# A change to a kernel

A Trainium2 kernel in raw Bass. Each change is traced through the code before it is run; then its result is given, and at the end why.

## The inputs

From the reference program:

~~~python
kernel_name = 'mk_gnn_ffn_d2_gnn_r16_4bb171'
~~~

The reference program's inputs, by name, type and shape:

~~~text
x: float32 [6250, 256]
src: int32 [100000]
dst: int32 [100000]
edge_attr_4: float32 [100000, 4]
edge_weight: float32 [100000]
L0_gnn_W1: float32 [256, 512]
L0_gnn_b1: float32 [512]
L0_gnn_W2: float32 [512, 256]
L0_gnn_b2: float32 [256]
L0_ffn_router_w: float32 [8, 256]
L0_ffn_w1: float32 [8, 256, 256]
L0_ffn_b1: float32 [8, 256]
L0_ffn_w2: float32 [8, 256, 256]
L0_ffn_b2: float32 [8, 256]
L1_gnn_mlp_w: float32 [5, 512, 256]
L1_gnn_mlp_b: float32 [5, 256]
L1_gnn_ew1: float32 [5, 1, 128]
L1_gnn_ew2: float32 [5, 3, 128]
L1_gnn_bn_g: float32 [5, 256]
L1_gnn_bn_b: float32 [5, 256]
L1_ffn_W_gat: float32 [256, 16]
L1_ffn_att_src: float32 [4, 4]
L1_ffn_att_dst: float32 [4, 4]
L1_ffn_b_gat: float32 [16]
L1_ffn_ln_gamma: float32 [16]
L1_ffn_ln_beta: float32 [16]
L1_ffn_W1: float32 [4, 256, 512]
L1_ffn_b1: float32 [4, 512]
L1_ffn_W2: float32 [4, 512, 256]
L1_ffn_b2: float32 [4, 256]
L1_ffn_edge_index: int32 [2, 65536]
~~~

## The kernel

This version passes the check below. Parts that the changes do not touch are left out, as marked.

~~~python
from contextlib import ExitStack
import concourse.bass as bass
from concourse import mybir
F32 = mybir.dt.float32
I32 = mybir.dt.int32
BF16 = mybir.dt.bfloat16
ALU = mybir.AluOpType
ACT = mybir.ActivationFunctionType
AX = mybir.AxisListType
ds = bass.ds
P = 128
N, D = 6250, 256
NT = -(-N // P)
NP = NT * P
FB = D // P
# ... lines 16 to 19 left out
GT = 7
NG = NT // GT
GW = GT * P
HW = GW // 2
U = 4
S = 4
SU = S * U
AHEAD = SU - U
V = 8
LAYERS = 5
HEADS, XD = 4, 4
# ... lines 31 to 35 left out
START = 1
# ... lines 37 to 46 left out
    def __init__(self, eng, sem, base=0):
        self.eng, self.sem, self.n = eng, sem, base
    def __call__(self, ins, wait=True):
# ... lines 50 to 53 left out
def hold(eng):
    eng.nop(nofuse=True)
# ... lines 56 to 60 left out
    def sb(self, name, shape, dt=F32):
        return self.ctx.enter_context(self.nc.sbuf_tensor(f"{self.name}_{name}", shape, dt))[:]
    def ps(self, name, shape):
        return self.ctx.enter_context(self.nc.psum_tensor(f"{self.name}_{name}", shape, F32))[:]
    def sem(self, name, dma=False, pool_dma=False):
        handle = self.nc.alloc_semaphore(f"{self.name}_{name}")
        if not pool_dma:
            self.sems.append(handle)
        if not (dma or pool_dma):
            self.nc.sync.sem_inc(handle, START)
        return handle
class Sort:
    def __init__(self, sp, sh, parts, T, nchunks, key, rec, row, cw):
        self.sh, self.parts, self.T, self.nchunks = sh, parts, T, nchunks
# ... lines 75 to 83 left out
        self.after = sp.sb("after", [NT, nchunks])
        self.sums = sp.ps("sums", [P, 512])
        self.earlier, self.all = self.sums[:, 0:NT], self.sums[:, 64:64 + NT]
# ... lines 87 to 89 left out
        self.link, self.summed, self.turned = sp.sem("link"), sp.sem("summed"), sp.sem("turned")
        self.after_done, self.winsum, self.rows_done = sp.sem("after_done"), sp.sem("winsum"), sp.sem("rows_done")
    def dve(self, nc, dve):
        sh, parts = self.sh, self.parts
        link = Chain(dve, self.link)
# ... lines 95 to 100 left out
        before = link.n
# ... lines 102 to 112 left out
        link = Chain(dve, self.link, before + NT)
# ... lines 114 to 120 left out
        before = link.n
        def placed(w, n):
            done = before + w * 3
# ... lines 124 to 141 left out
        link = Chain(dve, self.link, before + NT * 3)
# ... lines 143 to 159 left out
    def pe(self, nc, pe):
        sh, parts = self.sh, self.parts
# ... lines 162 to 174 left out
        self.parts, self.T, self.row, self.rec, self.table, self.words = parts, T, row, rec, table, words
# ... lines 176 to 213 left out
class Gather:
    def __init__(self, sp, nchunks, edges, words, table, width, tracked=True, place=True):
# ... lines 216 to 218 left out
        self.rows = [sp.sb(f"rows{s}", [P, U, width]) for s in range(S)] if place else None
        self.ready = [sp.sem(f"ready{s}") for s in range(S)]
        self.here = [sp.sem(f"here{s}", pool_dma=True) for s in range(S)]
        self.used = sp.sem("used") if tracked else None
    def act_set(self, nc, act, it, i, s):
        act.wait_ge(self.used, START + it * SU + s * U)
        nodes = self.edges[:, ds(i * SU + s * U, U), 0].bitcast(I32)
        nc.scalar.copy(self.idx[s], nodes).then_inc(self.ready[s], 1)
    def pool_set(self, nc, pool, it, s):
        pool.wait_ge(self.ready[s], START + it + 1)
        hold(pool)
        for u in range(U):
            nc.gpsimd.indirect_dma_start(
                out=self.rows[s][:, u, :], out_offset=None, in_=self.table,
                in_offset=bass.IndirectOffsetOnAxis(ap=self.idx[s][:, u:u + 1], axis=0)).then_inc(self.here[s], 16)
class Aggregate:
    def __init__(self, sp, sh, g, edges, cw, agg, weighted, agge=None, place=True):
        self.sh, self.g, self.edges, self.cw, self.agg, self.weighted, self.agge = sh, g, edges, cw, agg, weighted, agge
# ... lines 237 to 243 left out
    def dve(self, nc, dve, it0, edge_terms):
        turns = self.g.turns
        def turn(i, last):
# ... lines 247 to 256 left out
    def _matrices(self, nc, dve, it, i, s, edge_terms):
        dve.wait_ge(self.g.used, START + it * SU + s * U)
# ... lines 259 to 267 left out
        if edge_terms:
            dve.wait_ge(self.g.here[s], it * (16 * U) + 16 * U)
# ... lines 270 to 272 left out
    def _sums(self, nc, dve, it, i, s, edge_terms):
        for u, w in enumerate(windows_of(nc, mybir.EngineType.DVE, self.cw, i * SU + s * U, U)):
            dve.wait_ge(self.g.used, START + it * SU + (s * U + u + 1 + AHEAD))
            dve.wait_ge(self.added[(u - 1) % U], START + it * S + s + (u > 0))
# ... lines 277 to 279 left out
            if edge_terms:
                dve.wait_ge(self.edge_added, START + it * SU + (s * U + u + U))
                te = self.agge[:, ds(w * P, P)]
                nc.vector.tensor_tensor(te, te, self.bank[u][0:4, D:D + P], ALU.add).then_inc(self.edge_added, 1)
    def pe_set(self, nc, pe, it, s, edge_terms):
        pe.wait_ge(self.hot_ready, START + it * S + (s + 1))
        pe.wait_ge(self.g.here[s], it * (16 * U) + 16 * U)
        for u in range(U):
            pe.wait_ge(self.added[u], START + it * S + s)
            if edge_terms:
                pe.wait_ge(self.edge_added, START + it * SU + (s * U + u + 1))
# ... lines 291 to 297 left out
def group_rows(table, g):
    return table[ds(g * GW, GW), :].rearrange("(t p) d -> p t d", p=P)
class Ffn:
    def __init__(self, sp, sh, tok, E, HB, w1, b1, w2, b2, func, share, base, out):
        self.sh, self.tok, self.E, self.HB, self.func, self.share = sh, tok, E, HB, func, share
# ... lines 303 to 311 left out
        self.loaded, self.pre_done = sp.sem("loaded", dma=True), sp.sem("pre_done")
# ... lines 313 to 315 left out
        self.base_here, self.link, self.stored = sp.sem("base_here", dma=True), sp.sem("link"), sp.sem("stored")
# ... lines 317 to 326 left out
    def sp(self, nc, sp):
        def group(g):
            sp.wait_ge(self.stored, START + g * 16)
            hold(sp)
            sp.dma_start(self.acc, group_rows(self.base, g)).then_inc(self.base_here, 16)
            for j in range(4):
                sp.wait_ge(self.y_used[j], START + (g + 1) * (self.E * len(range(j, GT, 4))))
                hold(sp)
        with sp.Fori(0, NG - 1) as g:
            group(g)
            sp.dma_start(group_rows(self.out, g), self.acc).then_inc(self.stored, 16)
        group(NG - 1)
        rows = self.out.shape[0] - (NG - 1) * GW
        whole, rest = rows // P, rows % P
        at = (NG - 1) * GW
        sp.dma_start(self.out[at:at + whole * P, :].rearrange("(t p) d -> p t d", p=P),
                     self.acc[:, 0:whole, :]).then_inc(self.stored, 16)
        if rest:
            sp.dma_start(self.out[at + whole * P:at + rows, :], self.acc[0:rest, whole, :]).then_inc(self.stored, 16)
        sp.wait_ge(self.stored, START + NG * 16 + (16 if rest else 0))
    def pe(self, nc, pe):
        E, HB = self.E, self.HB
# ... lines 349 to 389 left out
    def dve(self, nc, dve):
        E = self.E
        dve.wait_ge(self.loaded, self.LOADS)
        hold(dve)
        with dve.Fori(0, NG) as g:
            dve.wait_ge(self.base_here, (g + 1) * 16)
            for e in range(E):
                for s in range(GT):
# ... lines 398 to 402 left out
                    nc.vector.scalar_tensor_tensor(a, self.b2[:, e, :], share, a, ALU.mult,
                                                   ALU.add).then_inc(self.link, 1)
                    dve.wait_ge(self.link, START + (g * E + e) * GT + s + 1)
                    dve.wait_ge(self.y_done, START + (g * E + e + self.nh) * GT + s + 1)
                    nc.vector.scalar_tensor_tensor(a, self.y[j][:, 0:D], share, a, ALU.mult,
# ... lines 408 to 422 stand in the diff
        if tok is not None:
            self.slot = sp.sb("slot", [P, GT, D])
            self.copied = [sp.sem(f"copied{j}") for j in range(2)]
            self.slotted = sp.sem("slotted")
        if head is not None:
            self.M = head_out.shape[2]
            self.prod = sp.ps("prod", [P, 512])
            self.head_done, self.head_used = sp.sem("head_done"), sp.sem("head_used")
        if add is not None:
            self.raw = sp.sb("raw", [P, FB, GW])
# ... lines 433 to 472 stand in the diff
                ins = nc.vector.bn_aggr(self.mv[:, t, :], self.stats[:, t, :])
            link(ins)
# ... lines 475 to 489 stand in the diff
                dve.wait_ge(self.head_done, START + (g + 1) * GT)
# ... lines 491 to 496 stand in the diff
        with pe.Fori(0, NG) as g:
            if self.add is not None:
                pe.wait_ge(self.applied, START + g + 1)
                for t in range(GT):
                    j = t % 2
                    pe.wait_ge(self.added[j], START + g * (4 - j) + t // 2)
                    for f in range(FB):
                        ins = nc.tensor.transpose(self.turn[j][:, f * P:(f + 1) * P],
                                                  self.raw[:, f, t * P:(t + 1) * P], self.sh.ident)
# ... lines 506 to 514 left out
            for t in range(GT):
# ... lines 516 to 521 left out
                ins.then_inc(self.turned, 1)
# ... lines 523 to 526 left out
    def act(self, nc, act):
        with act.Fori(0, NG) as g:
# ... lines 529 to 536 left out
            for t in range(GT if self.tok is not None else 0):
                j = t % 2
                act.wait_ge(self.turned, START + g * GT + t + 1)
                if self.head is not None:
                    act.wait_ge(self.head_done, START + g * GT)
                    nc.scalar.copy(self.slot[:, t, :], self.turn[2 + j][:, 0:D]).then_inc(self.slotted, 1)
                nc.scalar.copy(self.tok[:, :, ds((g * GT + t) * P, P)],
                               self.turn[2 + j][:, 0:D].rearrange("p (f n) -> p f n", f=FB)).then_inc(self.copied[j], 1)
class Degree:
    COLS = 16
    def __init__(self, sp, sh, win, place, out):
        self.sh, self.win, self.place, self.out = sh, win, place, out
# ... lines 549 to 555 left out
        self.made, self.link = sp.sem("made"), sp.sem("link")
        self.counted = sp.sem("counted")
        self.some_done, self.root_done = sp.sem("some_done"), sp.sem("root_done")
        self.dinv_done, self.turned = sp.sem("dinv_done"), sp.sem("turned")
        self.stored = sp.sem("stored", dma=True)
    def dve(self, nc, dve):
        sh, n = self.sh, self.COLS
# ... lines 563 to 574 left out
        link = Chain(dve, self.link)
# ... lines 576 to 579 left out
        nc.vector.tensor_tensor(self.dinv, self.dinv, self.low, ALU.mult).then_inc(self.dinv_done, 1)
        dve.wait_ge(self.turned, START + 1)
        link(nc.vector.tensor_copy(sh.dinv_col, self.col))
    def pe(self, nc, pe):
# ... lines 584 to 597 left out
        nc.tensor.transpose(self.col, self.dinv, self.sh.ident[0:NT, 0:NT]).then_inc(self.turned, 1)
# ... lines 599 to 601 left out
    def sp(self, nc, sp):
        sp.wait_ge(self.dinv_done, START + 1)
        sp.dma_start(self.out, self.dinv).then_inc(self.stored, 16)
        sp.wait_ge(self.stored, 16)
class Layers:
    TILES = NP // HW
    LAST = N - (NP // HW - 1) * HW
    def __init__(self, sp, sh, scat, edges, cw, table, mlp_w, mlp_b, ew1, ew2, bn_g, bn_b):
        self.sh, self.scat, self.d, self.table = sh, scat, (mlp_w, mlp_b, ew1, ew2, bn_g, bn_b), table
# ... lines 611 to 613 left out
        both = FB * GW
        place = sp.sb("place", [P, S * U * TW])
        self.g.rows = [place[:, s * U * TW:(s + 1) * U * TW].rearrange("p (u w) -> p u w", u=U) for s in range(S)]
# ... lines 617 to 621 left out
        self.rows = hots[:, 0:GT * TW].rearrange("p (t w) -> p t w", t=GT)
        self.w, self.ew = sp.sb("w", [P, 2 * FB, D]), sp.sb("ew", [4, D])
        self.b, self.bn_g, self.bn_b = (sp.sb(n, [P, LAYERS * FB]) for n in ("b", "bn_g", "bn_b"))
        self.stats, self.mv = sp.sb("stats", [P, FB, self.TILES, 6]), sp.sb("mv", [P, FB, 2])
        self.rstd, self.part = sp.sb("rstd", [P, FB]), sp.sb("part", [P, FB])
        self.turn = [sp.ps(f"turn{j}", [P, 512]) for j in range(2)]
        self.edge = sp.ps("edge", [P, 2, 512])
        self.link, self.var_done, self.root_done = sp.sem("link"), sp.sem("var_done"), sp.sem("root_done")
        self.loaded, self.w_here = sp.sem("loaded", dma=True), sp.sem("w_here", dma=True)
        self.normed, self.back = sp.sem("normed"), sp.sem("back")
        self.turned = sp.sem("turned")
        self.row_done = [sp.sem(f"row_done{j}") for j in range(2)]
        self.stored, self.zeroed = [sp.sem(f"stored{n}") for n in range(2)], sp.sem("zeroed")
# ... lines 635 to 641 left out
    def groups(self, eng, group):
        with eng.Fori(0, NG // 2) as i:
            for j in range(2):
                group(i * 2 + j, j)
        group(NG - 1, 0)
    def sp(self, nc, sp):
        mlp_w, mlp_b, ew1, ew2, bn_g, bn_b = self.d
        for to, src in ((self.b, mlp_b), (self.bn_g, bn_g), (self.bn_b, bn_b)):
            sp.dma_start(to, src.rearrange("l (f p) -> p (l f)", p=P),
                         allow_slow_non_contiguous=True).then_inc(self.loaded, 16)
        def layer(l, first):
# ... lines 653 to 656 left out
            sp.dma_start(self.ew[0:3, P:D], ew2[ds(l, 1)].rearrange("l k d -> (l k) d")).then_inc(self.w_here, 16)
            with sp.Fori(0, NG) as g:
                it = l * NG + g
                for n, (t0, t1) in enumerate(self.PARTS):
# ... lines 661 to 663 left out
                    sp.dma_start(group_rows(self.table, g)[:, t0:t1, :],
                                 self.rows[:, t0:t1, :]).then_inc(self.stored[n], 16)
        self.each(sp, layer)
    PARTS = ((0, GT // 2 + 1), (GT // 2 + 1, GT))
    def act(self, nc, act):
        sh = self.sh
        act.wait_ge(self.loaded, 48)
        nc.scalar.sem_inc(self.relu_done, 1)
        def layer(l, first):
            act.wait_ge(self.bn_ready, START + l + 1)
            hold(act)
            def group(g, j):
                it = l * NG + g
                func = ACT.Identity if first else ACT.Relu
                act.wait_ge(self.turned, START + it * GT)
                hold(act)
                for f in range(FB):
                    ins = nc.scalar.activation(self.slot[j][:, f, :], sh.h[:, f, ds(g * GW, GW)], func,
                                               bias=sh.shift[:, f:f + 1], scale=sh.scale[:, f:f + 1])
                ins.then_inc(self.normed, 1)
                if not first:
                    for f in range(FB):
                        here = sh.h[:, f, ds(g * GW, GW)]
                        ins = nc.scalar.activation(here, here, func, bias=sh.shift[:, f:f + 1],
                                                   scale=sh.scale[:, f:f + 1])
                    ins.then_inc(self.back, 1)
# ... lines 690 to 704 left out
    def pool(self, nc, pool):
        def layer(l, first):
# ... lines 707 to 712 left out
            for n in range(2):
                pool.wait_ge(self.stored[n], START + (l + 1) * (NG * 16))
# ... lines 715 to 722 left out
    def pe(self, nc, pe):
        sh = self.sh
        nc.tensor.sem_inc(self.g.used, AHEAD)
        nc.tensor.sem_inc(self.a.edge_added, U)
        nc.tensor.sem_inc(self.turned, GT)
        nc.tensor.sem_inc(self.mixed, 1)
        def layer(l, first):
            def group(g, j):
                it = l * NG + g
                pe.wait_ge(self.normed, START + it + 1)
                for t in range(GT):
                    b = t % 2
                    pe.wait_ge(self.row_done[b], START + it * (4 - b) + t // 2)
                    for f in range(FB):
                        ins = nc.tensor.transpose(self.turn[b][:, f * P:(f + 1) * P],
                                                  self.slot[j][:, f, t * P:(t + 1) * P], sh.ident)
                    ins.then_inc(self.turned, 1)
# ... lines 740 to 749 left out
            else:
                pe.wait_ge(self.back, START + l * NG)
# ... lines 752 to 781 left out
    def dve(self, nc, dve):
        sh = self.sh
# ... lines 784 to 789 left out
        before = link0.n
        def layer(l, first):
            with dve.Fori(0, NG) as g:
                it = l * NG + g
                for n, (t0, t1) in enumerate(self.PARTS):
                    dve.wait_ge(self.stored[n], START + it * 16)
                    nc.vector.tensor_copy(self.rows[:, t0:t1, D:TW], sh.dinv_col[:, ds(g * GT + t0, t1 - t0)].rearrange(
                        "p (t o) -> p t o", o=1).to_broadcast([P, t1 - t0, TW - D]))
                    for t in range(t0, t1):
                        dve.wait_ge(self.turned, START + it * GT + (t + 1 + GT))
                        nc.vector.tensor_scalar(self.rows[:, t, 0:D], self.turn[t % 2][:, 0:D],
                                                sh.dinv_col[:, ds(g * GT + t, 1)], None,
                                                ALU.mult).then_inc(self.row_done[t % 2], 1)
            dve.wait_ge(self.zeroed, START + l + 2)
            for n in range(2):
                dve.wait_ge(self.stored[n], START + (l + 1) * (NG * 16))
# ... lines 806 to 842 left out
            nc.vector.tensor_scalar(self.rstd, self.mv[:, :, 1], BN_EPS, None, ALU.add).then_inc(self.var_done, 1)
# ... lines 844 to 847 left out
            nc.vector.tensor_tensor(sh.shift, self.bn_b[:, ds(l * FB, FB)], self.part,
                                    ALU.subtract).then_inc(self.bn_ready, 1)
# ... lines 850 to 858 left out
class Shares:
# ... lines 860 to 864 left out
    def dve(self, nc, dve, link):
        E = self.E
        wide = lambda x: x.rearrange("p (t o) -> p t o", o=1).to_broadcast([P, NT, E])
        link(nc.vector.tensor_reduce(self.most, self.v, AX.X, ALU.max))
        nc.vector.tensor_tensor(self.ex, self.v, wide(self.most), ALU.subtract).then_inc(self.low_done, 1)
# ... lines 870 to 883 left out
class Attention:
    def __init__(self, sp, sh, h16, table, edges, cw, share, d):
        self.sh, self.h16, self.table, self.edges, self.cw, self.d = sh, h16, table, edges, cw, d
# ... lines 887 to 889 left out
        self.all = sh.agg.rearrange("p f n -> p (f n)")[:, 0:NC2 * AW].rearrange("p (c w) -> p c w", w=AW)
# ... lines 891 to 893 left out
        self.node = sp.sb("node", [P, NT, 2 * HEADS])
        self.top, self.low = sp.sb("top", [P, NT, HEADS]), sp.sb("low", [P, NT, HEADS])
        self.sums = sp.sb("sums", [P, NT, AW])
        self.cold = [sp.sb(f"cold{s}", [P, U, P], BF16) for s in range(S)]
        self.off = sp.sb("off", [P, HEADS, P], BF16)
        self.diag = [sp.sb(f"diag{s}", [P, U, HEADS, P]) for s in range(S)]
        self.hot, self.turned = ([d.rearrange("p u a n -> p (u a n)").bitcast(BF16)[:, h * V * P:(h + 1) * V * P].rearrange(
# ... lines 901 to 906 stand in the diff
        self.node3 = sp.sb("node3", [P, NT, 3, 2 * HEADS], BF16)
        self.banks = [sp.ps(f"banks{h}", [P, U, 512]) for h in range(2)]
        self.pt, self.pn = self.banks[0][:, 0, :].bitcast(BF16), [self.banks[0][:, 2 + h, :] for h in range(2)]
        self.pd = [self.banks[1][:, h, :] for h in range(2)]
        self.loaded, self.stored = sp.sem("loaded", dma=True), sp.sem("stored", dma=True)
        names = ("link", "rows_ready", "kept", "diag_done", "cold_ready", "maxed", "hot2", "turn_done", "turn_kept",
                 "nodes_done", "z_done", "ex_done", "split", "pay_done", "paid", "summed")
        (self.link, self.rows_ready, self.kept, self.diag_done, self.cold_ready, self.maxed, self.hot2, self.turn_done,
         self.turn_kept, self.nodes_done, self.z_done, self.ex_done, self.split, self.pay_done, self.paid,
         self.summed) = (sp.sem(n) for n in names)
# ... lines 917 to 920 left out
    def sp(self, nc, sp):
        for n, src in enumerate(self.d):
            sp.dma_start(self.att[:, n, :], src.partition_broadcast(P)).then_inc(self.loaded, 16)
        sp.wait_ge(self.rows_ready, START + 1)
        hold(sp)
        sp.dma_start(self.table.rearrange("(t p) w -> p t w", p=P), self.row).then_inc(self.stored, 16)
    def pool(self, nc, pool):
        pool.wait_ge(self.stored, 16)
        hold(pool)
        with pool.Fori(0, self.turns) as i:
            for s in range(S):
                self.g.pool_set(nc, pool, i, s)
    def act(self, nc, act):
        sh = self.sh
        nodes = lambda c: self.edges[:, ds(c, U), 0].bitcast(I32)
        for s in range(S):
            nc.scalar.copy(self.g.idx[s], nodes(s * U)).then_inc(self.g.ready[s], 1)
        with act.Fori(0, self.turns) as i:
# ... lines 939 to 958 stand in the diff
        keep_turned(0, 0)
        self.steps(act, step)
        act.wait_ge(self.var_done, START + 1)
        nc.scalar.activation(self.top[:, :, 0], self.top[:, :, 0], ACT.Sqrt).then_inc(self.root_done, 1)
        self.gate.act(nc, act)
    def steps(self, eng, step):
        with eng.Fori(0, self.pairs - 1) as i:
# ... lines 966 to 968 left out
            step(self.pairs * 2 - 2 + h, h, h == 1)
    def pe(self, nc, pe):
        sh = self.sh
        nc.tensor.sem_inc(self.spread, S)
        with pe.Fori(0, self.turns) as i:
# ... lines 974 to 979 stand in the diff
                    nc.tensor.matmul(bank, sh.ones, self.diag[s][:, u].rearrange("p a n -> p (a n)"), start=True,
                                     stop=False)
                    ins = nc.tensor.matmul(bank, self.cold[s][:, u, :], self.off.rearrange("p a n -> p (a n)"),
                                           start=False, stop=True)
                ins.then_inc(self.spread, 1)
        def look_up(k, h):
            pe.wait_ge(self.hot2, START + k + 1)
            pe.wait_ge(self.turn_kept, START + k)
            for u in range(V):
                ins = nc.tensor.transpose(self.pt[:, u * P:(u + 1) * P], self.hot[h][:, u, :], self.ident)
            ins.then_inc(self.turn_done, 1)
            windows = windows_of(nc, mybir.EngineType.PE, self.cw, k * V, V)
# ... lines 992 to 1001 stand in the diff
            for u in range(V):
                for q in range(3):
                    ins = nc.tensor.matmul(self.pd[h][:, u * 32:u * 32 + AW], self.hot[h][:, u, :],
                                           self.pay3[h][:, q, u, :], start=(q == 0), stop=(q == 2))
            ins.then_inc(self.paid, 1)
        def step(k, h, last):
            if not last:
                look_up(k + 1, 1 - h)
            pay(k, h)
        pe.wait_ge(self.reduced, START + self.turns * S + 2)
        look_up(0, 0)
        self.steps(pe, step)
    def dve(self, nc, dve):
        sh = self.sh
        link = Chain(dve, self.link)
# ... lines 1017 to 1019 left out
        for n, to in ((0, self.row[:, :, 0:HEADS]), (1, self.node[:, :, 0:HEADS])):
            link(nc.vector.tensor_tensor(self.prod, self.h16, across(n), ALU.mult))
            link(nc.vector.tensor_reduce(to, by_head(self.prod), AX.X, ALU.add))
        nc.vector.tensor_copy(self.row[:, :, HEADS:AW], self.h16).then_inc(self.rows_ready, 1)
        for a in range(HEADS):
            link(nc.vector.tensor_scalar(self.off[:, a, :], sh.ident, -BIG, None, ALU.mult))
        link(nc.vector.memset(self.top, -3e38))
        link(nc.vector.memset(self.sums, 0.0))
        nc.vector.sem_inc(self.reduced, 2)
        def matrices(k, c, s):
            dve.wait_ge(self.spread, START + k + 1)
            hold(dve)
            for u in range(U):
# ... lines 1033 to 1038 stand in the diff
                if not (last and s == S - 1):
                    matrices(k + 1, c + U, (s + 1) % S)
                red = self.red[s % 2]
# ... lines 1042 to 1047 stand in the diff
                    dve.wait_ge(self.maxed, START + c + u)
# ... lines 1049 to 1054 stand in the diff
        dve.wait_ge(self.maxed, START + NC2)
        link(nc.vector.tensor_tensor(self.top, self.top, self.node[:, :, 0:HEADS], ALU.add))
        link(nc.vector.tensor_scalar(self.low, self.top, 0.2, None, ALU.mult))
        link(nc.vector.tensor_tensor(self.node[:, :, HEADS:2 * HEADS], self.top, self.low, ALU.max))
        node_rest = self.prod[:, :, 0:2 * HEADS]
        link(nc.vector.tensor_copy(self.ident, sh.ident))
        link(nc.vector.tensor_copy(self.node3[:, :, 0, :], self.node))
        link(nc.vector.tensor_tensor(node_rest, self.node, self.node3[:, :, 0, :], ALU.subtract))
        link(nc.vector.tensor_copy(self.node3[:, :, 1, :], node_rest))
        link(nc.vector.tensor_tensor(self.node3[:, :, 2, :], node_rest, self.node3[:, :, 1, :], ALU.subtract))
        dve.wait_ge(self.kept, START + NC2 // U)
# ... lines 1066 to 1074 left out
        def cut(k, h, part):
# ... lines 1076 to 1079 left out
            elif part == 1:
                nc.vector.tensor_tensor(rest, pay, pay3[:, 0], ALU.subtract).then_inc(self.split, 1)
            elif part == 2:
                nc.vector.tensor_copy(pay3[:, 1], rest).then_inc(self.split, 1)
            else:
                nc.vector.tensor_tensor(pay3[:, 2], rest, pay3[:, 1], ALU.subtract).then_inc(self.pay_done, 1)
        def add(k, h, last=False):
            windows = windows_of(nc, mybir.EngineType.DVE, self.cw, k * V, V)
            dve.wait_ge(self.paid, START + k + 1)
            hold(dve)
            for u, w in enumerate(windows):
                dve.wait_ge(self.summed, START + k * V + u)
                to = self.sums[:, ds(w, 1), :].rearrange("p o c -> p (o c)")
                nc.vector.tensor_tensor(to, to, self.pd[h][:, u * 32:u * 32 + AW], ALU.add).then_inc(self.summed, 1)
                if u < 4 and not last:
# ... lines 1095 to 1109 stand in the diff
            pay = self.pay[h][:, :, HEADS:AW].rearrange("p u (a x) -> p u a x", a=HEADS)
            ex = self.pay[h][:, :, 0:HEADS].rearrange("p u (a o) -> p u a o", o=1).to_broadcast([P, V, HEADS, XD])
            nc.vector.tensor_tensor(pay, rows[:, :, HEADS:AW].rearrange("p u (a x) -> p u a x", a=HEADS), ex,
                                    ALU.mult).then_inc(self.split, 1)
            if first:
# ... lines 1115 to 1127 left out
        dve.wait_ge(self.summed, START + NC2)
# ... lines 1129 to 1131 left out
        wide = self.low.rearrange("p t (a o) -> p t a o", o=1).to_broadcast([P, NT, HEADS, XD])
# ... lines 1133 to 1141 left out
        nc.vector.tensor_scalar(mean, mean, 1.0 / HX, LN_EPS, ALU.mult, ALU.add).then_inc(self.var_done, 1)
# ... lines 1143 to 1150 left out
class AddTurned:
    def __init__(self, sp, sh, table):
        self.sh, self.table = sh, table
        self.x = [sp.sb(f"x{j}", [P, D]) for j in range(2)]
        self.turn = [sp.ps(f"turn{j}", [P, 512]) for j in range(2)]
        self.here = [sp.sem(f"here{j}", dma=True) for j in range(2)]
        self.turned = [sp.sem(f"turned{j}") for j in range(2)]
# ... lines 1158 to 1163 left out
    def sp(self, nc, sp):
        def load(t, j, n):
            sp.wait_ge(self.turned[j], START + n)
            hold(sp)
            sp.dma_start(self.x[j], self.table[ds(t * P, P), :]).then_inc(self.here[j], 16)
        self.tiles(sp, load)
    def pe(self, nc, pe):
        def turn(t, j, n):
            pe.wait_ge(self.here[j], n * 16 + 16)
# ... lines 1173 to 1176 left out
            ins.then_inc(self.turned[j], 1)
        self.tiles(pe, turn)
    def dve(self, nc, dve):
        def add(t, j, n):
            dve.wait_ge(self.turned[j], START + n + 1)
# ... lines 1182 to 1185 left out
def program(nc, x, src, dst, edge_attr_4, edge_weight, L0_gnn_W1, L0_gnn_b1, L0_gnn_W2, L0_gnn_b2, L0_ffn_router_w,
# ... lines 1187 to 1189 left out
    table = lambda name, shape: nc.dram_tensor(name, shape, F32, kind="Internal").ap()
    x0, xn0, x1, both1, x2, x3 = (table(n, [NP, D]) for n in ("x0", "xn0", "x1", "both1", "x2", "x3"))
# ... lines 1192 to 1196 left out
    with ExitStack() as whole:
        sb = lambda name, shape, dt=F32: whole.enter_context(nc.sbuf_tensor(name, shape, dt))[:]
        sh = Shared()
        rows = sb("rows", [P, NP])
        cwC, cwD = rows[32:33, 0:NC1].bitcast(I32), rows[64:65, 0:NC2].bitcast(I32)
        sh.agge = rows[0:4, :]
        sh.h, sh.agg = sb("h", [P, FB, NP]), sb("agg", [P, FB, NP])
        sh.ident, sh.iota, sh.ones, sh.below = (sb(n, [P, P]) for n in ("ident", "iota", "ones", "below"))
        sh.wincol = sb("wincol", [P, NT])
        sh.scale, sh.shift, sh.dinv_col = sb("scale", [P, FB]), sb("shift", [P, FB]), sb("dinv_col", [P, NT])
# ... lines 1207 to 1225 left out
        sh.chunkrow = take(P, NC1)
# ... lines 1227 to 1240 left out
        def setup(space):
# ... lines 1242 to 1245 left out
            loaded, stored = sp_.sem("loaded", dma=True), sp_.sem("stored", dma=True)
            const, padded, recs, ready = (sp_.sem(n) for n in ("const", "padded", "recs", "ready"))
            cut1 = lambda a: a.rearrange("(p t) -> p t", p=E1P)
            with nc.Block() as block:
                @block.sync
                def _(sp):
                    sp.dma_start(src_sb, cut1(src)).then_inc(loaded, 16)
# ... lines 1253 to 1258 left out
                    sp.dma_start(x0[0:N, :], x).then_inc(stored, 16)
                    sp.wait_ge(padded, START + 4)
                    hold(sp)
                    sp.dma_start(x0[N:NP, :], zero).then_inc(stored, 16)
                    for pad, lst in zip(pads, (listA, listC, listD)):
                        sp.dma_start(lanes(lst), pad.rearrange("p c w -> p (c w)")).then_inc(stored, 16)
                    sp.wait_ge(stored, 5 * 16)
                    sp.wait_ge(recs, START + 1)
                @block.gpsimd
                def _(pool):
# ... lines 1269 to 1276 left out
                    nc.gpsimd.memset(sh.ident, 0.0).then_inc(const, 1)
# ... lines 1278 to 1291 left out
                def _(act):
# ... lines 1293 to 1296 left out
                    nc.scalar.copy(recC.bitcast(I32)[:, :, 0], src_sb)
                    nc.scalar.copy(recC[:, :, 2:6], attr_sb)
                    nc.scalar.copy(recD.bitcast(I32)[:, :, 0], from_sb).then_inc(recs, 1)
                @block.vector
                def _(dve):
                    dve.wait_ge(loaded, 6 * 16)
                    dve.wait_ge(ready, START + 1)
                    sort.dve(nc, dve)
                @block.tensor
                def _(pe):
# ... lines 1307 to 1313 stand in the diff
                deg = Degree(space("deg"), sh, sortC.win, recC[:, :, 1], dinv)
                sortD = Sort(space("sortD"), sh, P, E2T, NC2, to_sb, recD, rowD, cwD)
                with nc.Block() as block:
                    @block.sync
                    def _(sp):
                        norm.sp(nc, sp)
                        deg.sp(nc, sp)
                    @block.scalar
                    def _(act):
                        norm.act(nc, act)
# ... lines 1324 to 1339 left out
        def first_sums(space):
# ... lines 1341 to 1344 left out
            here, zeroed = sp_.sem("here", dma=True), sp_.sem("zeroed")
            with nc.Block() as block:
                @block.sync
                def _(sp):
                    sp.dma_start(edges.rearrange("p c w -> p (c w)"), lanes(listA)).then_inc(here, 16)
                @block.scalar
                def _(act):
                    act.wait_ge(here, 16)
# ... lines 1353 to 1362 left out
                def _(dve):
                    nc.vector.memset(sh.agg, 0.0).then_inc(zeroed, 1)
                    dve.wait_ge(zeroed, START + 1)
                    dve.wait_ge(here, 16)
# ... lines 1367 to 1389 left out
        def dense(space, ffn, pool_part=None, ones=None):
            with nc.Block() as block:
# ... lines 1392 to 1402 left out
                def _(dve):
                    if ones is not None:
                        tile, done = ones
                        nc.vector.memset(tile, 1.0).then_inc(done, 1)
                        dve.wait_ge(done, START + 1)
# ... lines 1408 to 1412 left out
        def first_ffn(space):
# ... lines 1414 to 1419 left out
            dense(space, ffn, lambda pool: scatC.pool(nc, pool, sum(PARTS_C[:1]), PARTS_C[1], False),
                  (share, sp_.sem("done")))
        def first_mixture(space):
            sp_ = space("mix")
            share = sp_.sb("share", [P, NT, XB])
            with ExitStack() as part:
# ... lines 1426 to 1428 left out
                norm = Norm(space2("norm"), sh, x1, both=both1, tok=sh.agg, head=head, head_out=logits)
                gate = Shares(space2("gate"), logits, XB, True, share)
                head_here, link, done = q.sem("head_here", dma=True), q.sem("link"), q.sem("done")
                with nc.Block() as block:
# ... lines 1433 to 1450 left out
                    def _(dve):
                        norm.dve(nc, dve)
                        dve.wait_ge(norm.head_used, START + NG)
# ... lines 1454 to 1460 left out
        def messages(space):
# ... lines 1462 to 1464 left out
            here = sp_.sem("here", dma=True)
            with ExitStack() as part:
                space2 = lambda n: Space(nc, part, sp_.sems, "msg_" + n)
                norm = Norm(space2("norm"), sh, x2, tok=sh.h)
                with nc.Block() as block:
                    @block.sync
                    def _(sp):
                        sp.dma_start(edges.rearrange("p c w -> p (c w)"), lanes(listC)).then_inc(here, 16)
                        sp.dma_start(sh.dinv_row, dinv.rearrange("t p -> (t p)").partition_broadcast(P)).then_inc(here, 16)
                        norm.sp(nc, sp)
                        sp.wait_ge(here, 32)
# ... lines 1476 to 1502 left out
        def last_mixture(space):
            sp_ = space("gat")
            share = sp_.sb("share", [P, NT, XD])
            with ExitStack() as part:
# ... lines 1507 to 1509 left out
                here = q.sem("here", dma=True)
                with ExitStack() as part1:
                    space3 = lambda n: Space(nc, part1, sp_.sems, "gat_" + n)
                    head = space3("head").sb("w", [P, FB, HX])
                    norm = Norm(space3("norm"), sh, x2, tok=sh.h, head=head, head_out=h16, add=sh.h, summed=x3)
                    with nc.Block() as block:
                        @block.sync
                        def _(sp):
                            sp.dma_start(head, L1_ffn_W_gat.rearrange("(f p) m -> p f m", p=P)).then_inc(here, 16)
                            sp.dma_start(edges[:, 0:NC2, :].rearrange("p c w -> p (c w)"),
                                         lanes(listD)).then_inc(here, 16)
                            norm.sp(nc, sp)
                            sp.wait_ge(here, 32)
# ... lines 1523 to 1581 left out
~~~

## The check

Each version is built for the chip and then run in the instruction-level simulator with its race detector on. The run must end, and the outputs must be finite and agree with the reference within bounds. A version can fail by a data race, a semaphore race, a deadlock, NaN or inf, wrong values, a read of memory that it has not written, or a refusal by the build. The simulator fills memory that was never written with NaN and refuses most reads of bytes that still belong to an earlier tile. The race detector takes semaphore waits and drains, with what follows from them, as order. Queue order serves between TensorE's matmuls and transposes, except in the row-tile case below; on another engine it does not order a compute instruction's write after an earlier compute instruction's read, whatever the distance. It also counts as data races, when nothing orders them, two engines on one PSUM bank and 32-partition quadrant, reads included; two matmuls from different row tiles of one tiling mode into one bank and quadrant; and two Pool instructions in which different Q7 cores both read or both write the same 16 partitions, the cores being counted from each operand's start partition. A wait on an engine's compute instruction covers its earlier compute instructions. Most reads of SBUF or PSUM bytes last written under another tensor's name are refused, padding included.

## Change 1, to the kernel above

~~~diff
--- before.py
+++ after.py
@@ -408,15 +408,17 @@
                                                    ALU.add).then_inc(self.y_used[j], 1)
 class Norm:
     def __init__(self, sp, sh, src, normed=None, both=None, tok=None, head=None, head_out=None, add=None,
-                 summed=None):
+                 summed=None, depth=2):
         self.sh, self.src, self.normed, self.both, self.tok = sh, src, normed, both, tok
         self.head, self.head_out, self.add, self.summed = head, head_out, add, summed
-        self.x, self.xn = sp.sb("x", [P, GT, D]), sp.sb("xn", [P, GT, D])
+        self.depth = depth
+        self.x, self.xn = [sp.sb(f"x{j}", [P, GT, D]) for j in range(depth)], sp.sb("xn", [P, GT, D])
         self.sum = sp.sb("sum", [P, GT, D]) if both is not None else None
         self.stats, self.mv, self.rstd = sp.sb("stats", [P, GT, 6]), sp.sb("mv", [P, GT, 2]), sp.sb("rstd", [P, GT])
         if tok is not None:
             self.turn = [sp.ps(f"turn{j}", [P, 512]) for j in range(4)]
-        self.here, self.link, self.stored = sp.sem("here", dma=True), sp.sem("link"), sp.sem("stored")
+        self.here = [sp.sem(f"here{j}", dma=True) for j in range(depth)]
+        self.link, self.stored = sp.sem("link"), sp.sem("stored")
         self.var_done, self.root_done = sp.sem("var_done"), sp.sem("root_done")
         self.turned, self.xn_done, self.out_done = sp.sem("turned"), sp.sem("xn_done"), sp.sem("out_done")
         self.stores = (normed is not None) + (both is not None) + (summed is not None)
@@ -433,40 +435,58 @@
             self.applied = sp.sem("applied")
             self.added = [sp.sem(f"added{j}") for j in range(2)]
             self.add_turned = sp.sem("add_turned")
+    def groups(self, eng, group):
+        with eng.Fori(0, NG // 2) as i:
+            for j in range(2):
+                group(i * 2 + j, j, i, False)
+        group(NG - 1, 0, NG // 2, True)
     def sp(self, nc, sp):
-        with sp.Fori(0, NG) as g:
-            sp.wait_ge(self.stored, START + g * (16 * self.stores))
+        def load(g, j):
+            sp.dma_start(self.x[j % self.depth], group_rows(self.src, g)).then_inc(self.here[j % self.depth], 16)
+        def load_next(g, j):
+            done = g + (2 - self.depth)
+            sp.wait_ge(self.stored, START + done * (16 * self.stores))
             hold(sp)
-            sp.wait_ge(self.out_done, START + g)
+            sp.wait_ge(self.out_done, START + done)
             hold(sp)
-            sp.dma_start(self.x, group_rows(self.src, g)).then_inc(self.here, 16)
+            load(g + 1, j + 1)
+        def store(g, j):
             if self.summed is not None:
                 sp.wait_ge(self.added[0], START + (g + 1) * 4)
                 hold(sp)
                 sp.wait_ge(self.added[1], START + (g + 1) * 3)
                 hold(sp)
-                sp.dma_start(group_rows(self.summed, g), self.x).then_inc(self.stored, 16)
+                sp.dma_start(group_rows(self.summed, g), self.x[j % self.depth]).then_inc(self.stored, 16)
             sp.wait_ge(self.out_done, START + g + 1)
             hold(sp)
             if self.normed is not None:
                 sp.dma_start(group_rows(self.normed, g), self.xn).then_inc(self.stored, 16)
             if self.both is not None:
                 sp.dma_start(group_rows(self.both, g), self.sum).then_inc(self.stored, 16)
+        def group(g, j, i, last):
+            if self.depth == 2 and not last:
+                load_next(g, j)
+            store(g, j)
+            if self.depth == 1 and not last:
+                load_next(g, j)
+        load(0, 0)
+        self.groups(sp, group)
         sp.wait_ge(self.stored, START + NG * 16 * self.stores)
     PER = 3
     def dve(self, nc, dve):
-        with dve.Fori(0, NG) as g:
+        def group(g, j, i, last):
+            x = self.x[j % self.depth]
             link = Chain(dve, self.link, g * self.PER)
-            dve.wait_ge(self.here, (g + 1) * 16)
+            dve.wait_ge(self.here[j % self.depth], (i if self.depth == 2 else g) * 16 + 16)
             if self.add is not None:
                 for t in range(GT):
                     dve.wait_ge(self.add_turned, START + g * GT + t + 1)
-                    nc.vector.tensor_tensor(self.x[:, t, :], self.x[:, t, :], self.turn[t % 2][:, 0:D],
+                    nc.vector.tensor_tensor(x[:, t, :], x[:, t, :], self.turn[t % 2][:, 0:D],
                                             ALU.add).then_inc(self.added[t % 2], 1)
                 dve.wait_ge(self.added[0], START + (g + 1) * 4)
                 dve.wait_ge(self.added[1], START + (g + 1) * 3)
             for t in range(GT):
-                ins = nc.vector.bn_stats(self.stats[:, t, :], self.x[:, t, :])
+                ins = nc.vector.bn_stats(self.stats[:, t, :], x[:, t, :])
             link(ins)
             hold(dve)
             for t in range(GT):
@@ -475,15 +495,17 @@
             nc.vector.tensor_scalar(self.rstd, self.mv[:, :, 1], LN_EPS, None, ALU.add).then_inc(self.var_done, 1)
             dve.wait_ge(self.root_done, START + g + 1)
             link(nc.vector.reciprocal(self.rstd, self.rstd))
+            if self.normed is not None or self.both is not None:
+                dve.wait_ge(self.stored, START + g * (16 * self.stores))
             if self.tok is not None:
                 dve.wait_ge(self.turned, START + g * GT)
             for t in range(GT):
-                ins = nc.vector.tensor_scalar(self.xn[:, t, :], self.x[:, t, :], self.mv[:, t, 0:1],
+                ins = nc.vector.tensor_scalar(self.xn[:, t, :], x[:, t, :], self.mv[:, t, 0:1],
                                               self.rstd[:, t:t + 1], ALU.subtract, ALU.mult)
                 ins.then_inc(self.xn_done, 1)
             dve.wait_ge(self.xn_done, START + (g + 1) * GT)
             if self.both is not None:
-                nc.vector.tensor_tensor(self.sum, self.x, self.xn, ALU.add).then_inc(self.out_done, 1)
+                nc.vector.tensor_tensor(self.sum, x, self.xn, ALU.add).then_inc(self.out_done, 1)
             else:
                 nc.vector.sem_inc(self.out_done, 1)
             if self.head is not None:
@@ -491,6 +513,7 @@
                 nc.vector.tensor_copy(self.head_out[:, ds(g * GT, GT), :],
                                       self.prod[:, 0:GT * 64].rearrange("p (t m) -> p t m", t=GT)[:, :, 0:self.M]
                                       ).then_inc(self.head_used, 1)
+        self.groups(dve, group)
     def pe(self, nc, pe):
         if self.add is None and self.tok is None:
             return
@@ -901,6 +924,7 @@
             "p (u n) -> p u n", u=V) for h in range(2)] for d in self.diag[0:2])
         self.ident = sp.sb("ident", [P, P], BF16)
         self.red = [sp.sb(f"red{h}", [P, U, HEADS]) for h in range(2)]
+        self.target = sp.sb("target", [P, V, 2 * HEADS])
         self.z, self.z2 = sp.sb("z", [P, V, HEADS]), sp.sb("z2", [P, V, HEADS])
         self.pay, self.pay_rest = [sp.sb(f"pay{h}", [P, V, AW]) for h in range(2)], sp.sb("pay_rest", [P, V, AW])
         self.pay3 = [sp.sb(f"pay3_{h}", [P, 3, V, AW], BF16) for h in range(2)]
@@ -939,20 +963,19 @@
             for s in range(S):
                 act.wait_ge(self.g.here[s], i * (16 * U) + 16 * U)
                 c = i * SU + s * U
-                hold(act)
-                nc.scalar.copy(self.all[:, ds(c, U), :], self.g.rows[s]).then_inc(self.kept, 1)
                 act.wait_ge(self.spread, START + i * S + (s + 1))
-                for u in range(U):
+                for u in range(U - 1):
                     for a in range(HEADS):
                         ins = nc.scalar.activation(self.diag[s][:, u, a, :], sh.ident, ACT.Copy,
                                                    scale=self.g.rows[s][:, u, a:a + 1])
                 ins.then_inc(self.diag_done, 1)
+                act.wait_ge(self.kept, START + i * S + (s + 1))
                 nc.scalar.copy(self.g.idx[s], nodes(c + SU)).then_inc(self.g.ready[s], 1)
         def keep_turned(k, h):
             act.wait_ge(self.turn_done, START + k + 1)
             nc.scalar.copy(self.turned[h].rearrange("p u n -> p (u n)"), self.pt).then_inc(self.turn_kept, 1)
         def step(k, h, last):
-            act.wait_ge(self.z_done, START + k * 3 + 3)
+            act.wait_ge(self.z_done, START + k * 4 + 4)
             nc.scalar.activation(self.pay[h][:, :, 0:HEADS], self.z, ACT.Exp).then_inc(self.ex_done, 1)
             if not last:
                 keep_turned(k + 1, 1 - h)
@@ -974,6 +997,7 @@
             for s in range(S):
                 pe.wait_ge(self.diag_done, START + i * S + (s + 1))
                 pe.wait_ge(self.cold_ready, START + i * S + (s + 1))
+                pe.wait_ge(self.kept, START + i * S + (s + 1))
                 pe.wait_ge(self.reduced, START + i * S + (s + 1))
                 for u in range(U):
                     bank = self.banks[s % 2][:, u, :]
@@ -992,10 +1016,9 @@
             pe.wait_ge(self.turn_kept, START + k + 1)
             hold(pe)
             for u, w in enumerate(windows):
-                for q in range(3):
-                    ins = nc.tensor.matmul(self.pn[h][:, u * 2 * HEADS:(u + 1) * 2 * HEADS], self.turned[h][:, u, :],
-                                           self.node3[:, ds(w, 1), q, :].rearrange("p o c -> p (o c)"),
-                                           start=(q == 0), stop=(q == 2))
+                ins = nc.tensor.matmul(self.pn[h][:, u * 6 * HEADS:(u + 1) * 6 * HEADS], self.turned[h][:, u, :],
+                                       self.node3[:, ds(w, 1), :, :].rearrange("p o q c -> p (o q c)"),
+                                       start=True, stop=True)
             ins.then_inc(self.nodes_done, 1)
         def pay(k, h):
             pe.wait_ge(self.pay_done, START + k + 1)
@@ -1033,6 +1056,15 @@
                 ins = nc.vector.tensor_scalar(self.cold[s][:, u, :], sh.iota, self.edges[:, ds(c + u, 1), 1], None,
                                               ALU.not_equal)
             ins.then_inc(self.cold_ready, 1)
+        def keep(i, s):
+            dve.wait_ge(self.g.here[s], i * (16 * U) + 16 * U)
+            hold(dve)
+            rows = self.g.rows[s]
+            nc.vector.tensor_copy(self.all[:, ds(i * SU + s * U, U), :], rows)
+            wide = [P, HEADS, P]
+            nc.vector.tensor_tensor(self.diag[s][:, U - 1], sh.ident.rearrange("p (o n) -> p o n", o=1).to_broadcast(wide),
+                                    rows[:, U - 1, 0:HEADS].rearrange("p (a o) -> p a o", o=1).to_broadcast(wide),
+                                    ALU.mult).then_inc(self.kept, 1)
         def largest(i, last):
             for s in range(S):
                 k, c = i * S + s, i * SU + s * U
@@ -1042,6 +1074,10 @@
                 dve.wait_ge(self.spread, START + k + (1 + S))
                 nc.vector.tensor_reduce(red, self.banks[s % 2].rearrange("p u (a n) -> p u a n", a=HEADS), AX.X,
                                         ALU.max).then_inc(self.reduced, 1)
+                if s + 1 < S:
+                    keep(i, s + 1)
+                elif not last:
+                    keep(i + 1, 0)
                 windows = windows_of(nc, mybir.EngineType.DVE, self.cw, c, U)
                 dve.wait_ge(self.reduced, START + k + 3)
                 for u, w in enumerate(windows):
@@ -1049,6 +1085,7 @@
                     to = self.top[:, ds(w, 1), :]
                     nc.vector.tensor_tensor(to, to, red[:, u:u + 1, :], ALU.max).then_inc(self.maxed, 1)
         matrices(0, 0, 0)
+        keep(0, 0)
         with dve.Fori(0, self.turns - 1) as i:
             largest(i, False)
         largest(self.turns - 1, True)
@@ -1095,15 +1132,19 @@
                     cut(k + 1, 1 - h, u)
         def step(k, h, last, first=False):
             rows = self.all[:, ds(k * V, V), :]
-            pn = self.pn[h][:, 0:V * 2 * HEADS].rearrange("p (u c) -> p u c", u=V)
+            parts = self.pn[h][:, 0:V * 6 * HEADS].rearrange("p (u q c) -> p u c q", u=V, q=3)
             dve.wait_ge(self.nodes_done, START + k + 1)
             dve.wait_ge(self.ex_done, START + k)
             hold(dve)
-            nc.vector.tensor_tensor(self.z, rows[:, :, 0:HEADS], pn[:, :, 0:HEADS], ALU.add).then_inc(self.z_done, 1)
-            dve.wait_ge(self.z_done, START + k * 3 + 1)
+            nc.vector.tensor_reduce(self.target, parts, AX.X, ALU.add).then_inc(self.z_done, 1)
+            dve.wait_ge(self.z_done, START + k * 4 + 1)
+            nc.vector.tensor_tensor(self.z, rows[:, :, 0:HEADS], self.target[:, :, 0:HEADS],
+                                    ALU.add).then_inc(self.z_done, 1)
+            dve.wait_ge(self.z_done, START + k * 4 + 2)
             nc.vector.scalar_tensor_tensor(self.z2, self.z, 0.2, self.z, ALU.mult, ALU.max).then_inc(self.z_done, 1)
-            dve.wait_ge(self.z_done, START + k * 3 + 2)
-            nc.vector.tensor_tensor(self.z, self.z2, pn[:, :, HEADS:2 * HEADS], ALU.subtract).then_inc(self.z_done, 1)
+            dve.wait_ge(self.z_done, START + k * 4 + 3)
+            nc.vector.tensor_tensor(self.z, self.z2, self.target[:, :, HEADS:2 * HEADS],
+                                    ALU.subtract).then_inc(self.z_done, 1)
             if not last:
                 edge_matrices(k + 1, 1 - h)
             dve.wait_ge(self.ex_done, START + k + 1)
@@ -1307,7 +1348,7 @@
                     pe.wait_ge(ready, START + 1)
                     sort.pe(nc, pe)
         def place_first(space):
-            norm = Norm(space("norm"), sh, x0, normed=xn0)
+            norm = Norm(space("norm"), sh, x0, normed=xn0, depth=1)
             scat = Scatter(space("scat"), E1P, E1T, NC1, rowA, recA, listA, RA)
             with ExitStack() as psum:
                 sortC = Sort(space("sortC"), sh, E1P, E1T, NC1, dst_sb, recC, rowC, cwC)
~~~

### Trace

1. The hunks in order.
 - Norm fields: `x` becomes a list of `depth` tiles, `here` a list of `depth` DMA semaphores.
 - Norm `groups`: NG=7, so i=0..2 with j=0,1, then `group(6, 0, 3, True)`.
 - Norm `sp`: loads are issued one group ahead (depth 2) or after the store (depth 1).
 - Norm `dve`: per-slot `here` wait, and a new `stored` wait before `xn`.
 - Attention: new tile `target`.
 - ACT: loses the copy into `all` and column u=3 of `diag`, gains a `kept` wait; its `z_done` factor becomes 4.
 - PE: an added `kept` wait, and `pn` in 24 columns per u.
 - DVE: new `keep`, called in `largest`; `step` gets a reduce into `target`.
 - `place_first`: depth=1.

2. Norm loads, depth 2. `load(0,0)` fills x[0]. At g=0, `load_next` waits for `out_done` START+0 and fills x[1]. At g=1 it waits START+1 and fills x[0] for group 2, after group 0 is done. At g=5 it fills x[0] with group 6 after `out_done` START+5, so group 4 has finished. Is x[0] still being read by the `summed` store of group 4? `stored` START+5*16 is waited for as well, so that store has landed. The slot is free each time.

3. The `here` counts. here[0] receives groups 0, 2, 4, 6, reaching 16, 32, 48, 64; DVE waits `i*16+16` for i=0..3. here[1] receives 1, 3, 5, reaching 48 at i=2. Can two loads be in flight on one semaphore? Load g+1 follows `out_done` of group g-1, whose DVE work already waited for the previous load on that slot. No. At depth 1 the wait is g*16+16 on one slot, and `done = g + 1` makes load g+1 follow stores and work of group g. The Trainium skill's DMA page states that one semaphore per in-flight slot is what makes a full count mean landed data; that is the layout here.

4. Dropping the old full gate: what protects `xn` and `sum`? In group g+1 DVE writes `xn`, which the normed store and the sum instruction of group g read. `dve.wait_ge(self.stored, START + g * (16 * self.stores))` requires the stores of all earlier groups, and those stores were issued after `out_done`, hence after the sum instruction. `sum` is covered likewise. For tok-only Norms the readers are PE transposes, covered by `turned` START+g*GT. Could the `stored` wait be met by the wrong store? The wait runs only with `normed` or `both`; the printed calls with those have one store per group, and store g needs `out_done` g+1, later than this wait. At g=6 the final store may join a store still in flight for `summed`, but only the closing wait for the total follows. Single meaning each time.

5. DVE-internal reuse without the load gate. `stats` is reread only by `bn_aggr`, which `link` waits for; `mv` and `rstd` are read by the xn instructions, which `xn_done` START+(g+1)*GT waits for. PER=3 matches bn_stats, bn_aggr, reciprocal. `prod` is read by the copy into `head_out`; any PE matmul of the next group needs `slotted`, thus `turned`, thus `xn_done` from a later DVE instruction, which covers the copy.

6. Attention `keep`, index walk. `keep(0,0)`; then in `largest(i)`, s=0..2 call keep(i,1..3), s=3 calls keep(i+1,0) unless last. That is S per turn, in order k=0,1,2,..., matching every wait `START + i*S + (s+1)` and the final START+NC2//U. The gather wait is 64 for i=0, 128 for i=1, equal to what ACT uses.

7. Does `keep` overwrite `diag[s][:, 3]` while PE still reads the previous turn's? It has no `spread` wait of its own. Before `keep` for k+1, DVE passed `dve.wait_ge(self.spread, START + k + (1 + S))`: with PE's initial S, PE has finished set k, and set k+1-S is earlier. For k=3 the next slot is 0, whose set 0 is long finished. keep(0,0) has no earlier reader. Closed. ACT writes u=0..2, DVE u=3; PE waits for `diag_done` and `kept`, so all four columns are written before the matmul.

8. `rows[s]` reuse. Pool overwrites after `ready[s]`, which ACT raises after `act.wait_ge(self.kept, START + i * S + (s + 1))`. `kept` sits on the multiply, later than the copy into `all`, and a wait covers earlier ones; ACT's own reads precede its increment. Safe.

9. Is there a cycle? PE set k needs keep(k), which follows reduce k-1, which needs PE set k-1. keep(i+1,0) needs the second gather in slot 0, which needs ACT's idx copy of (i,0), which needs kept(i,0), earlier in DVE order. ACT at k needs spread of k-S, already past. `reduced` START+k+1 with the initial 2 asks for k-1 reduces. Every chain points back; overlap shrinks but nothing locks.

10. Operands of `keep`: ident [P,1,128] and rows [P,4,1] broadcast to [P,4,128], both SBUF starting at partition 0, output [P,4,128] fp32. Identity times a scalar gives the same diagonal as ACT's scaled Copy.

11. The merged node matmul. `node3` is [P,NT,3,8], so one window is 24 contiguous bf16; output columns u*24 to 8*24=192 of 512 fit one bank. `start=True` each time clears bits, not data, as the Trainium skill's PSUM page has it, and no later matmul accumulates, so u=0 survives u=7. The view `(u q c) -> p u c q` reduces over q=3, giving [P,8,8], equal to `target`; all 192 columns were written.

12. `z_done`: four increments per step, waits k*4+1, +2, +3 and ACT +4. Can the reduce of step k+1 overwrite `target` while the subtract of step k reads it? `ex_done` START+k+1 follows ACT's wait for the fourth increment, so the subtract is done. pn[h] reuse at k+2: PE's pay(k) waits `pay_done`, after that exponential. Banks pt, pn[0], pn[1] differ, so the reduce meets no PE write.

13. Space: each depth-2 Norm grows by 7168 bytes per partition, `target` by 256. Totals are in left-out lines and cannot be formed; `place_first` stays at one tile. Left-out users of `z_done` or `norm.x` are likewise unseen.

14. Nothing printed leads to a failure. The riskiest new access is the DVE write of `diag[s][:, U-1]`, closed by the `spread` wait before the reduce in `largest`. Remaining risk is SBUF room for the doubled `x`. The forecast is that it passes.

Verdict before the run: it passes the check (chance of passing: 83 in 100).

### Result

The version passed the check.

## Why change 1 passed

A near version failed with a semaphore race:

~~~text
SemaphoreRace: DVE (I-3405) waits for semaphore $190 mix_norm_here >= 16, which can be met by SP (I-3017) (incremented it to 16) and also by SP (I-3041) (incremented it to 32): on hardware the wait may pass after either.
~~~

From that version to this one:

~~~diff
--- before.py
+++ after.py
@@ -418,5 +418,6 @@
         if tok is not None:
             self.turn = [sp.ps(f"turn{j}", [P, 512]) for j in range(4)]
-        self.here, self.link, self.stored = sp.sem("here", dma=True), sp.sem("link"), sp.sem("stored")
+        self.here = [sp.sem(f"here{j}", dma=True) for j in range(depth)]
+        self.link, self.stored = sp.sem("link"), sp.sem("stored")
         self.var_done, self.root_done = sp.sem("var_done"), sp.sem("root_done")
         self.turned, self.xn_done, self.out_done = sp.sem("turned"), sp.sem("xn_done"), sp.sem("out_done")
@@ -438,9 +439,9 @@
         with eng.Fori(0, NG // 2) as i:
             for j in range(2):
-                group(i * 2 + j, j, False)
-        group(NG - 1, 0, True)
+                group(i * 2 + j, j, i, False)
+        group(NG - 1, 0, NG // 2, True)
     def sp(self, nc, sp):
         def load(g, j):
-            sp.dma_start(self.x[j % self.depth], group_rows(self.src, g)).then_inc(self.here, 16)
+            sp.dma_start(self.x[j % self.depth], group_rows(self.src, g)).then_inc(self.here[j % self.depth], 16)
         def load_next(g, j):
             done = g + (2 - self.depth)
@@ -463,5 +464,5 @@
             if self.both is not None:
                 sp.dma_start(group_rows(self.both, g), self.sum).then_inc(self.stored, 16)
-        def group(g, j, last):
+        def group(g, j, i, last):
             if self.depth == 2 and not last:
                 load_next(g, j)
@@ -474,8 +475,8 @@
     PER = 3
     def dve(self, nc, dve):
-        def group(g, j, last):
+        def group(g, j, i, last):
             x = self.x[j % self.depth]
             link = Chain(dve, self.link, g * self.PER)
-            dve.wait_ge(self.here, (g + 1) * 16)
+            dve.wait_ge(self.here[j % self.depth], (i if self.depth == 2 else g) * 16 + 16)
             if self.add is not None:
                 for t in range(GT):
~~~

The easiest place to break is Norm's new prefetch. At depth 2 `load_next(0, 0)` needs only `out_done` and `stored` at their starting values, so group 1's load can be in flight while DVE still waits for group 0.

In the near version both loads did `.then_inc(self.here, 16)` and DVE waited `dve.wait_ge(self.here, (g + 1) * 16)`. The message names that: I-3405 waits `mix_norm_here` >= 16, which I-3017 or I-3041 can meet. I-3017, which brings the semaphore to 16, is `load(0, 0)`; I-3041, which brings it to 32, is the load of group 1.

The passing version has `self.here = [sp.sem(f"here{j}", dma=True) for j in range(depth)]`. Slot 0 takes groups 0, 2, 4, 6 (16 to 64) and slot 1 takes 1, 3, 5 (16 to 48), against waits of `i*16+16`. On one slot, load g+1 follows `out_done` of group g-1, which came after DVE's wait for that slot's previous load, so only one increment can meet each wait.

The rule, which step 3 cites from the DMA page: two DMAs in flight must not share a semaphore when a wait is for the earlier one alone, since the later one's early engine completions can fill the earlier one's count. Stale data in the near version on a chip is not run.

The trace in hindsight. The forecast was right. Step 3 decided it: it asked whether two loads can be in flight on one semaphore and closed that with the per-slot counts 16 to 64 and 16 to 48, which recount correctly, as does the `out_done` argument. In step 5 the protection of `prod` ("needs `slotted`, thus `turned`, thus `xn_done`") rests on PE lines that are left out. Step 13 could not form the space total; the pass settles that it fits, and that left-out users of `z_done` and `norm.x` do not break the check. Step 14 named the `diag` write as riskiest, whereas the near version failed at `here`, which step 3 had already closed.

To carry over. When a change prefetches DMA loads into a second buffer, check that each buffer has its own completion semaphore, or that the later load is ordered after the earlier load's completion or after the wait for it, and that a load into a slot is issued only after the consumer has waited for that slot's previous load.
